# A change to a kernel

A Trainium2 kernel in raw Bass. Each change is traced through the code before it is run; then its result is given, and at the end why.

## The inputs

From the reference program:

~~~python
kernel_name = 'mk_recurrent_d1_jaxref_r4_699e76'
~~~

The reference program's inputs, by name, type and shape:

~~~text
L0_attn_x: float32 [4, 512, 512]
L0_attn_wq: float32 [2048, 512]
L0_attn_wk: float32 [512, 512]
L0_attn_wv: float32 [512, 512]
L0_attn_wo: float32 [512, 2048]
L0_ffn_gate_w: float32 [512, 1536]
L0_ffn_up_w: float32 [512, 1536]
L0_ffn_down_w: float32 [1536, 512]
L0_ffn_gate_scale: float32 [1536]
L0_ffn_up_scale: float32 [1536]
L0_ffn_down_scale: float32 [512]
~~~

## The kernel

This version passes the check below. Parts that the changes do not touch are left out, as marked.

~~~python
from contextlib import ExitStack
import concourse.bass as bass
from concourse import mybir
F32 = mybir.dt.float32
F32R = mybir.dt.float32r
I32 = mybir.dt.int32
ALU = mybir.AluOpType
ACT = mybir.ActivationFunctionType
P = 128
NB, S, D = 4, 512, 512
H, HKV, DH = 16, 4, 128
FF = 1536
EPS = 1e-5
KT = D // P
TT = S // P
MT = FF // P
NG = HKV
# ... lines 18 to 31 stand in the diff
PARTS = 3
NPARTS = MT * PARTS
WRING = 6
MRING = 3
MLEAD = MRING - 1
LN_AT = {(0, m): TT + m // 3 for m in (2, 5, 8, 10)} | {(1, m): 2 * TT + m for m in range(2 * TT)}
TRING = 3
QK = 1 + HG
# ... lines 40 to 46 stand in the diff
        def sb(name, shape, dt=F32, scope=ctx):
            return scope.enter_context(nc.sbuf_tensor(name, shape, dt))
# ... lines 49 to 54 stand in the diff
        x_sb = sb("x_sb", [P, 2, TT, D], scope=early)
        magic = sb("magic", [P, MRING, KT * P], scope=early)
        early_end = nc.sbuf_base
        early.close()
        aw = sb("aw", [P, 2, PT, KT, P], F32R)
        rope = sb("rope", [P, 2, S])
        assert nc.sbuf_base >= early_end
        mlp = ExitStack()
        xn123 = sb("xn123", [P, NB - 1, 2, KT, S], F32R, scope=mlp)
        gu_w = sb("gu_w", [P, MT, 3, KT, P], F32R, scope=mlp)
        fz = sb("fz", [P, 2, S], scope=mlp)
        fsplit = sb("fsplit", [P, FRING, 2, S], F32R, scope=mlp)
        gout = sb("gout", [P, KT, S], scope=mlp)
        scale_sb = sb("scale_sb", [P, 2 * MT + KT], scope=mlp)
        stats = sb("stats", [P, TT, 6], scope=mlp)
        mv = sb("mv", [P, TT, 2], scope=mlp)
        rs = sb("rs", [P, 6, TT], scope=mlp)
        rstd = sb("rstd", [P, NB, TT], scope=mlp)
        nmr = sb("nmr", [P, NB, TT], scope=mlp)
# ... lines 74 to 99 stand in the diff
            return xn123[:, tb - 1, part, k, :]
        x0_in = [sem(f"x0_in{i}") for i in range(TT)]; x_in = [sem("x_in0"), sem("x_in1")]; w_in = [sem(f"w_in{i}") for i in range(WRING)]; const_in = sem("const_in"); ident_sem = sem("ident_sem")
        stats_d = sem("stats_d"); var_d = sem("var_d"); pow_c = sem("pow_c"); pow_d = sem("pow_d"); newton = sem("newton")
        rstd_d = sem("rstd_d")
        normed = sem("normed"); ln_t = sem("ln_t"); ln_hi = sem("ln_hi"); ln_lo = sem("ln_lo")
        k_exp = sem("k_exp"); k_made = sem("k_made"); k_added = sem("k_added"); w_ready = sem("w_ready")
        gu_done = sem("gu_done"); silu_d = sem("silu_d"); f_d = sem("f_d"); f_hi = sem("f_hi"); f_lo = sem("f_lo")
# ... lines 107 to 118 stand in the diff
        def ln_ps(i):
            return down_ps[i] if i < TT else bank[7]
        def run_steps(eng, step):
            def group(g, final):
                step(g * NB, g, 0, start=True, final=final)
                with eng.Fori(1, NB - 1) as b:
                    step(b + g * NB, g, b, final=final)
                step(g * NB + (NB - 1), g, NB - 1, edge=not final, final=final, last=final)
            with eng.Fori(0, NG - 1) as g:
                group(g, False)
            group(NG - 1, True)
        @block.sync
        def _(sp):
            def load_x(tb):
                sp.dma_start(x_sb[:, tb % 2], x_nat[tb]).then_inc(x_in[tb % 2], 16)
            def load_w(q):
                if q >= WRING:
                    sp.wait_ge(w_ready, q - WRING + 1)
                sp.dma_start(stage[:, q % WRING, :], mlp_w[q // PARTS, :, q % PARTS, :]).then_inc(w_in[q % WRING], 16)
            def spill_xn(tb):
                sp.wait_ge(ln_lo, TT * (tb + 1))
                src = xn0[:] if tb == 0 else xn123[:, tb - 1]
                sp.dma_start(xn_dram[tb], src.bitcast(F32)).then_inc(xn_out, 16)
            def store_gates(tb):
                for d in range(KT):
                    sp.wait_ge(gate_d, tb * KT + d + 1)
                    sp.dma_start(g_dram[d, :, bass.ts(tb, S)], gout[:, d, :]).then_inc(gate_out, 16)
            for j in range(TT):
                sp.dma_start(x_sb[:, 0, j, :], x_nat[0, :, j, :]).then_inc(x0_in[j], 16)
            sp.dma_start(ident[:], ident_in).then_inc(ident_sem, 16)
# ... lines 149 to 154 stand in the diff
                if q == 8:
                    sp.wait_ge(ln_t, TT)
                    load_x(2)
                if q == 10:
                    spill_xn(0)
            spill_xn(1)
            load_x(3)
# ... lines 162 to 167 stand in the diff
            load_aw(0)
            sp.dma_start(rope[:], rope_tab).then_inc(rope_in, 16)
            store_gates(1)
# ... lines 171 to 181 stand in the diff
            def load_fin(b, u):
                sp.dma_start(fin_in[:, u % FINR, 0, :], x_t[u, :, bass.ts(b, S)]).then_inc(fin_ld[u % FINR], 16)
                sp.dma_start(fin_in[:, u % FINR, 1, :], g_dram[u, :, bass.ts(b, S)]).then_inc(fin_ld[u % FINR], 16)
            def group(g, final):
# ... lines 186 to 194 stand in the diff
                        sp.wait_ge(ow_lo, g * HG + HG)
                        sp.dma_start(stage[:], attn_w[g + 1]).then_inc(aw_in, 16)
                    if b == NB - 1 and not final:
                        sp.wait_ge(aw_lo, g * PT + 2 * PT)
                        sp.dma_start(stage[:, 0:HG, :], out_w[g + 1]).then_inc(ow_in, 16)
                    if not (final and b >= NB - 2):
                        load_xn(n + 1, (b + 2) % NB)
                    if final:
                        for u in range(KT):
                            sp.wait_ge(fin_d, b * KT + u + 1)
                            sp.dma_start(out[u, :, bass.ts(b, S)], fin[:, u % 2, :]).then_inc(stored[u % 2], 16)
                            if u + FINR < KT:
                                load_fin(b, u + FINR)
# ... lines 208 to 211 left out
            for parity in range(2):
                sp.wait_ge(stored[parity], 8 * KT * NB)
        @block.scalar
        def _(act):
# ... lines 216 to 220 left out
            def norm_hi(i):
# ... lines 222 to 224 left out
                act.copy(dst, ln_ps(i)[:].rearrange("p (k c) -> p k c", k=KT)).then_inc(ln_hi, 1)
            def silu_gate(tb, m):
                act.wait_ge(gu_done, tb * (2 * MT) + 2 * m + 1)
                if m >= 2 or not (isinstance(tb, int) and tb == 0):
                    act.wait_ge(f_lo, tb * MT + m - 1)
                act.activation(fz[:, m % 2, :], gu_ps[(2 * m) % 3][:], ACT.Silu,
                               scale=scale_sb[:, m:m + 1]).then_inc(silu_d, 1)
            def fuse_hi(tb, m):
                act.wait_ge(f_d, tb * MT + m + 1)
                if m >= FRING or not (isinstance(tb, int) and tb == 0):
                    act.wait_ge(down_d, tb * MT + m - FRING + 1)
                act.copy(fsplit[:, m % FRING, 0, :], fz[:, m % 2, :]).then_inc(f_hi, 1)
            def gates(tb):
                act.wait_ge(down_d, tb * MT + MT)
                if not (isinstance(tb, int) and tb == 0):
                    act.wait_ge(gate_out, tb * (16 * KT))
                for d in range(KT):
                    act.activation(gout[:, d, :], down_ps[d][:], ACT.Silu,
                                   scale=scale_sb[:, 2 * MT + d:2 * MT + d + 1]).then_inc(gate_d, 1)
# ... lines 244 to 259 left out
            def aw_split_hi(g, t):
                act.wait_ge(aw_in, g * 16 + 16)
                act.copy(aw[:, 0, t, :, :], stage[:, t, :]).then_inc(aw_hi, 1)
            def ow_split_hi(g, h):
                act.wait_ge(ow_in, g * 16 + 16)
                if h == 0:
                    if_later(act, g, lambda: act.wait_ge(out_d, g * (NB * KT)))
                act.copy(ow[:, 0, h, :], stage[:, h, :]).then_inc(ow_hi, 1)
            with act.Fori(2, NB) as tb:
                for m in range(MT):
                    silu_gate(tb, m)
                    fuse_hi(tb, m)
                    if m == FLAG - 1:
                        gates(tb - 1)
            for t in range(2):
                aw_split_hi(0, t)
# ... lines 276 to 281 stand in the diff
                act.wait_ge(qk_sum, n * QK + r + 1)
                if not first:
                    act.wait_ge(score_d, n * NBL)
                dst = k_r[:, 0, :] if r == 0 else q_r[:, 0, r - 1, :]
                act.copy(dst, rot1[:, r % RRING, :]).then_inc(qk_hi, 1)
            def turn(n, r):
                first = isinstance(n, int) and n == 0
# ... lines 289 to 291 left out
                if r >= RRING:
                    act.wait_ge(qk_sum, n * QK + r - RRING + 1)
                elif r == 0 and not first:
                    act.wait_ge(qk_sum, n * QK)
                act.copy(rot2[0:ROT, r % RRING, :], ps[ROT:, :])
                act.copy(rot2[ROT:, r % RRING, :], ps[0:ROT, :]).then_inc(turned, 1)
            def copy_vt(n):
                act.wait_ge(proj_d, n * PT + 2)
                if not (isinstance(n, int) and n == 0):
                    act.wait_ge(vt_d, n)
                act.copy(vt_sb[:], proj_ps[1][:]).then_inc(vt_copied, 1)
# ... lines 303 to 310 stand in the diff
                    for other in beside.get(r, ()):
                        other()
                    turn(n, r)
# ... lines 314 to 360 stand in the diff
            def mean_var(tb):
                if tb >= 1:
                    dve.wait_ge(x_in[tb % 2], 16 * ((tb + 1) // 2))
                if tb >= 1:
                    dve.wait_ge(rstd_d, tb)
# ... lines 366 to 374 left out
            def inv_std(tb):
                dve.wait_ge(pow_d, tb + 1)
                c = 9 * tb + 4
                dve.tensor_tensor(rs[:, 3, :], rs[:, 2, :], rs[:, 2, :], ALU.mult).then_inc(newton, 1)
                dve.wait_ge(newton, c + 1)
                dve.tensor_tensor(rs[:, 4, :], rs[:, 3, :], rs[:, 0, :], ALU.mult).then_inc(newton, 1)
                dve.wait_ge(newton, c + 2)
                dve.tensor_scalar(rs[:, 5, :], rs[:, 4, :], -0.5, 1.5, ALU.mult, ALU.add).then_inc(newton, 1)
                dve.wait_ge(newton, c + 3)
                dve.tensor_tensor(rstd[:, tb, :], rs[:, 5, :], rs[:, 2, :], ALU.mult).then_inc(newton, 1)
                dve.wait_ge(newton, c + 4)
                dve.tensor_tensor(rs[:, 3, :], mv[:, :, 0], rstd[:, tb, :], ALU.mult).then_inc(newton, 1)
                dve.wait_ge(newton, c + 5)
                dve.tensor_scalar(nmr[:, tb, :], rs[:, 3, :], -1.0, None, ALU.mult).then_inc(rstd_d, 1)
            def norm_lo(i):
# ... lines 390 to 394 left out
                dve.tensor_tensor(lo, ln_ps(i)[:].rearrange("p (k c) -> p k c", k=KT), hi.bitcast(F32),
                                  ALU.subtract).then_inc(ln_lo, 1)
            def w_magic(q):
# ... lines 398 to 403 left out
                dve.tensor_scalar(magic[:, q % MRING, :], magic[:, q % MRING, :], F8_SCALE, F8_FLOOR,
                                  ALU.mult, ALU.max).then_inc(k_made, 1)
            def w_round(q):
                dve.wait_ge(k_added, q + 1)
                dve.tensor_tensor(gu_w[:, q // PARTS, q % PARTS, :, :],
                                  stage[:, q % WRING, :].rearrange("p (k c) -> p k c", k=KT),
                                  magic[:, q % MRING, :].rearrange("p (k c) -> p k c", k=KT),
                                  ALU.subtract).then_inc(w_ready, 1)
            def fuse(tb, m):
                dve.wait_ge(gu_done, tb * (2 * MT) + 2 * m + 2)
                dve.wait_ge(silu_d, tb * MT + m + 1)
                dve.scalar_tensor_tensor(out=fz[:, m % 2, :], in0=gu_ps[(2 * m + 1) % 3][:],
                                         scalar=scale_sb[:, MT + m:MT + m + 1], in1=fz[:, m % 2, :],
                                         op0=ALU.mult, op1=ALU.mult).then_inc(f_d, 1)
# ... lines 418 to 445 left out
            def aw_split_lo(g, t):
                dve.wait_ge(aw_hi, g * PT + t + 1)
                dve.tensor_tensor(aw[:, 1, t, :, :],
                                  stage[:, t, :].rearrange("p (k c) -> p k c", k=KT),
                                  aw[:, 0, t, :, :].bitcast(F32), ALU.subtract).then_inc(aw_lo, 1)
            def ow_split_lo(g, h):
                dve.wait_ge(ow_hi, g * HG + h + 1)
                dve.tensor_tensor(ow[:, 1, h, :], stage[:, h, :], ow[:, 0, h, :].bitcast(F32),
                                  ALU.subtract).then_inc(ow_lo, 1)
            with dve.Fori(2, NB) as tb:
                for m in range(MT):
                    fuse(tb, m)
            for t in range(PT):
                aw_split_lo(0, t)
# ... lines 460 to 473 stand in the diff
            def qk_rest(n, r):
                dve.wait_ge(qk_hi, n * QK + r + 1)
                dst, hi = (k_r[:, 1, :], k_r[:, 0, :]) if r == 0 else (q_r[:, 1, r - 1, :], q_r[:, 0, r - 1, :])
                dve.tensor_tensor(dst, rot1[:, r % RRING, :], hi.bitcast(F32), ALU.subtract).then_inc(qk_lo, 1)
            def v_rest(n):
# ... lines 479 to 506 stand in the diff
            def finish(n, b, u):
                accumulate(n, b, u)
                dve.wait_ge(acc_d, n * KT + KT + u + 1)
                loads = len(range(u % FINR, KT, FINR))
                dve.wait_ge(fin_ld[u % FINR], b * (32 * loads) + (u // FINR + 1) * 32)
                dve.tensor_tensor(fin_in[:, u % FINR, 1, :], acc[:, b, u, :], fin_in[:, u % FINR, 1, :],
                                  ALU.mult).then_inc(fin_p, 1)
# ... lines 514 to 516 left out
                else:
                    if_later(dve, b, lambda: dve.wait_ge(stored[u % 2], b * (KT // 2) * 16))
                dve.tensor_tensor(fin[:, u % 2, :], fin_in[:, u % FINR, 1, :], fin_in[:, u % FINR, 0, :],
                                  ALU.add).then_inc(fin_d, 1)
            def step(n, g, b, start=False, edge=False, final=False, last=False):
                for t in range(HEAD, NBL):
# ... lines 523 to 547 stand in the diff
                        finish(n, b, u)
# ... lines 549 to 556 stand in the diff
            dve.sem_inc(acc_d, KT)
            run_steps(dve, step)
        @block.gpsimd
        def _(pool):
            pool.memset(rs[:, 1, :], -0.5).then_inc(pow_c, 1)
# ... lines 562 to 571 left out
            def fuse_rest(tb, m):
                pool.wait_ge(f_hi, tb * MT + m + 1)
                pool.tensor_tensor(fsplit[:, m % FRING, 1, :], fz[:, m % 2, :], fsplit[:, m % FRING, 0, :].bitcast(F32),
                                   ALU.subtract).then_inc(f_lo, 1)
# ... lines 576 to 578 left out
            for tb in range(2):
                for m in range(MT):
# ... lines 581 to 585 left out
                    if (tb, m) in ((0, 10), (1, 1)):
                        power(2 + tb)
                    fuse_rest(tb, m)
            with pool.Fori(2, NB) as tb:
                for m in range(MT):
# ... lines 591 to 616 stand in the diff
            def products(dst, pairs, start=True, stop=True):
                for x, (a, b) in enumerate(pairs):
                    last = pe.matmul(dst, a, b, start=start and x == 0, stop=stop and x == len(pairs) - 1)
                return last
            def ln_transpose(i):
# ... lines 622 to 624 left out
                for k in range(KT):
                    last = pe.transpose(ln_ps(i)[:, bass.ts(k, P)], x_sb[:, i // TT % 2, i % TT, bass.ts(k, P)], ident[:])
                last.then_inc(ln_t, 1)
            def gate_up(tb, m, s):
                q = 2 * m + s
                first = isinstance(tb, int) and tb == 0
                if not first or q >= 3:
                    was = q - 3
                    pe.wait_ge(f_d if was % 2 else silu_d, tb * MT + was // 2 + 1)
                products(gu_ps[q % 3][:], [(gu_w[:, m, s, k, :], xn_tb(tb, part, k))
                                           for part in range(2) for k in range(KT)]).then_inc(gu_done, 1)
            def down(tb, m):
                pe.wait_ge(f_lo, tb * MT + m + 1)
# ... lines 638 to 643 left out
                for d in range(KT):
                    last = products(down_ps[d][:], [(gu_w[:, m, 2, d, :], fsplit[:, m % FRING, part, :]) for part in range(2)],
                                    start=(m == 0), stop=(m == MT - 1))
                last.then_inc(down_d, 1)
# ... lines 648 to 666 left out
            with pe.Fori(2, NB) as tb:
                for m in range(MT):
# ... lines 669 to 672 left out
                    else:
                        down(tb - 1, m - FLAG + MT)
            SPLIT = [(0, 0), (0, 1), (1, 0)]
            def project(n, tile, g_edge=None):
                first = isinstance(n, int) and n == 0
                if g_edge is not None:
                    pe.wait_ge(aw_lo, g_edge * PT + tile + 1)
                if tile == 0 and not first:
                    pe.wait_ge(xn_in, n * 16)
# ... lines 682 to 688 stand in the diff
                                            for a, c in SPLIT for k in range(KT)]).then_inc(proj_d, 1)
# ... lines 690 to 725 stand in the diff
                elif u == 1:
                    if not last:
                        pe.wait_ge(rot_d, n * QK + QK + 2)
                elif u == 2:
                    if not last:
                        pe.wait_ge(rot_d, n * QK + 2 * QK)
                else:
                    pe.wait_ge(acc_d, n * KT + KT + 1)
                products(out_ps[u][:], [(ow[:, a, h, bass.ts(u, P)], o_r[:, c, h, :])
                                        for h in range(HG) for a, c in SPLIT]).then_inc(out_d, 1)
            def step(n, g, b, start=False, edge=False, final=False, last=False):
                g_edge = g + 1 if edge else None
                for t in range(HEAD, NBL + LAG):
                    if t < NBL:
                        scores(n, t)
                    if t == NBL and not last:
                        project(n + 1, 0, g_edge)
# ... lines 743 to 754 stand in the diff
            pe.wait_ge(f_d, NB * MT - 1)
            down(NB - 1, MT - 2)
            project(0, 0, 0)
            down(NB - 1, MT - 1)
            pe.wait_ge(silu_d, NB * MT)
            pe.wait_ge(f_d, NB * MT)
# ... lines 761 to 766 stand in the diff
def if_later(eng, n, wait):
    if not isinstance(n, int) or n > 0:
        wait()
def _constants():
    import numpy as np
    f = np.float32
    inv = f(1.0) / np.power(f(10000.0), np.arange(0, DH, 2, dtype=f) / f(DH)).astype(f)
    angle = (np.arange(S, dtype=f)[:, None] * inv[None, :]).astype(f).T.astype(np.float64)
    cos, sin = np.cos(angle), np.sin(angle)
# ... lines 776 to 785 stand in the diff
    import concourse.bacc as bacc
    from concourse.bass_utils import run_bass_kernel_spmd
    c = np.ascontiguousarray
    x = np.asarray(L0_attn_x)
    x_nat = c(x.reshape(NB, TT, P, D).transpose(0, 2, 1, 3))
    x_t = c(x.reshape(NB * S, KT, P).transpose(1, 2, 0))
    wq = np.asarray(L0_attn_wq).reshape(NG, HG, DH, KT, P)
    wk = np.asarray(L0_attn_wk).reshape(NG, 1, DH, KT, P)
    wv = np.asarray(L0_attn_wv).reshape(NG, 1, DH, KT, P)
    attn_w = c(np.concatenate([wk, wv, wq], axis=1).transpose(0, 4, 1, 3, 2).reshape(NG, P, PT, KT * P))
    out_w = c(np.asarray(L0_attn_wo).reshape(D, NG, HG, P).transpose(1, 3, 2, 0))
    gu = [np.asarray(w).reshape(KT, P, MT, P).transpose(2, 1, 0, 3) for w in (L0_ffn_gate_w, L0_ffn_up_w)]
    dw = np.asarray(L0_ffn_down_w).reshape(MT, P, KT, P)
# ... lines 799 to 807 stand in the diff
    attention_mlp_kernel(nc, *args, out)
    r = run_bass_kernel_spmd(nc, [{f"in_{k}": a for k, a in arrays.items()}], core_ids=[0])
    got = r.results[0]["out_t"]
    return got.reshape(D, NB, S).transpose(1, 2, 0)
~~~

## The check

Each version is built for the chip and then run in the instruction-level simulator with its race detector on. The run must end, and the outputs must be finite and agree with the reference within bounds. A version can fail by a data race, a semaphore race, a deadlock, NaN or inf, wrong values, a read of memory that it has not written, or a refusal by the build. The simulator fills memory that was never written with NaN and refuses most reads of bytes that still belong to an earlier tile. The race detector takes semaphore waits and drains, with what follows from them, as order. Queue order serves between TensorE's matmuls and transposes, except in the row-tile case below; on another engine it does not order a compute instruction's write after an earlier compute instruction's read, whatever the distance. It also counts as data races, when nothing orders them, two engines on one PSUM bank and 32-partition quadrant, reads included; two matmuls from different row tiles of one tiling mode into one bank and quadrant; and two Pool instructions in which different Q7 cores both read or both write the same 16 partitions, the cores being counted from each operand's start partition. A wait on an engine's compute instruction covers its earlier compute instructions. Most reads of SBUF or PSUM bytes last written under another tensor's name are refused, padding included.

## Change 1, to the kernel above

~~~diff
--- before.py
+++ after.py
@@ -18,14 +18,24 @@
 HG = H // HKV
 PT = 2 + HG
 ROT = DH // 2
-BLOCKS = [(i, j) for i in range(TT) for j in range(i + 1)]
+HALF = S // 2
+BLOCKS = [(3, 0, HG, 3, 1), (2, 0, 2, 2, 2), (2, 2, 2, 2, 2), (0, 0, HG, 1, 1), (1, 0, HG, 1, 1), (0, 0, HG, 0, 1)]
 NBL = len(BLOCKS)
-LAST = [max(t for t, (i, _) in enumerate(BLOCKS) if i == q) for q in range(TT)]
+OTILES = [(slice(0, 2), slice(HALF, S)), (slice(2, 4), slice(HALF, S)),
+          (slice(0, HG), slice(P, 2 * P)), (slice(0, HG), slice(0, P))]
+ODONE = [1, 2, 4, 5]
+OF_BLOCK = [None, 0, 1, 2, 2, 3]
+NOT = len(OTILES)
 LAG = 3
-SRING = 4
+VD = HALF // P
+QD = HG // 2
+SC = VD + QD
+NEL = SC + NBL
+NDEC = VD + NBL
+SRING = 5
 HEAD = 3
 RRING = 3
-AW_AT = (3, 5, 7, 9)
+AW_AT = (3, 4, 5)
 FINR = 3
 FLAG = 2
 FRING = FLAG + 1
@@ -40,7 +50,7 @@
 EXP_MASK = 0x7F800000
 F8_SCALE = 1.5 * 2.0**20
 F8_FLOOR = 1.5 * 2.0**14
-def attention_mlp_kernel(nc, x_nat, x_t, attn_w, out_w, mlp_w, scales, rope_tab, decay_tab, ident_in, out):
+def attention_mlp_kernel(nc, x_nat, x_t, attn_w, out_w, mlp_w, scales, rope_tab, decay_tab, q_decay_tab, k_decay_tab, ident_in, out):
     ctx = ExitStack()
     with ctx:
         sem = lambda name: ctx.enter_context(nc.semaphore(name))
@@ -49,6 +59,7 @@
         xn_dram = nc.dram_tensor("xn_split", (NB, P, 2, KT, S), F32, kind="Internal").ap()
         g_dram = nc.dram_tensor("mlp_gate", (KT, P, NB * S), F32, kind="Internal").ap()
         ident = sb("ident", [P, P])
+        k_decay = sb("k_decay", [P, NG, VD, HG])
         xn0 = sb("xn0", [P, 2, KT, S], F32R)
         stage = sb("stage", [P, WRING, KT * P])
         early = ExitStack()
@@ -74,26 +85,30 @@
         mlp.close()
         q_r = sb("q_r", [P, 2, HG, S], F32R)
         k_r = sb("k_r", [P, 2, S], F32R)
+        kn_r = sb("kn_r", [P, 2, VD, DH], F32R)
         v_r = sb("v_r", [P, 2, TT, DH], F32R)
+        st_r = sb("st_r", [P, 2, HG, DH], F32R)
         ow = sb("ow", [P, 2, HG, D], F32R)
-        s_sb = sb("s_sb", [P, TRING, HG, P])
         vt_sb = sb("vt_sb", [P, S])
+        d_sb = sb("d_sb", [P, SRING, S])
+        d_r = sb("d_r", [P, SRING, 2, S], F32R)
+        o_r = sb("o_r", [P, 2, HG, S], F32R)
         acc = sb("acc", [P, NB, KT, S])
-        o_r = sb("o_r", [P, 2, HG, S], F32R)
-        s_r = sb("s_r", [P, SRING, 2, HG, P], F32R)
-        decay = sb("decay", [P, TT, HG, P])
+        decay = sb("decay", [P, HG, 2, P])
         rot1 = sb("rot1", [P, RRING, S])
         rot2 = sb("rot2", [P, RRING, S])
-        fin_in = sb("fin_in", [P, FINR, 2, S])
+        q_decay = sb("q_decay", [P, HG, HALF])
         fin = sb("fin", [P, 2, S])
+        fin_in = stage[:].rearrange("p (r t) s -> p r t s", t=2)
         bank = [ctx.enter_context(nc.psum_tensor(f"bank{i}", [P, 512], F32)) for i in range(8)]
         down_ps = bank[0:4]
         gu_ps = bank[4:7]
         sc_ps = bank[0:3]
-        o_ps = [bank[3], bank[6]]
+        o_ps = [bank[3], bank[6], bank[7], bank[3]]
+        inter_ps = o_ps[0:2]
         proj_ps = [bank[4], bank[5], bank[0], bank[1], bank[2], bank[4]]
         out_ps = [bank[5], bank[0], bank[4], bank[5]]
-        vt_ps = bank[7]
+        vt_ps, kt_ps, st_ps = bank[6], bank[7], bank[3]
         def xn_tb(tb, part, k):
             if isinstance(tb, int) and tb == 0:
                 return xn0[:, part, k, :]
@@ -107,12 +122,14 @@
         down_d = sem("down_d"); gate_d = sem("gate_d"); gate_out = sem("gate_out"); xn_out = sem("xn_out")
         aw_in = sem("aw_in"); aw_hi = sem("aw_hi"); aw_lo = sem("aw_lo")
         ow_in = sem("ow_in"); ow_hi = sem("ow_hi"); ow_lo = sem("ow_lo")
-        rope_in = sem("rope_in"); decay_in = sem("decay_in"); xn_in = sem("xn_in")
+        rope_in = sem("rope_in"); decay_in = sem("decay_in"); k_decay_in = sem("k_decay_in"); xn_in = sem("xn_in")
         zeroed = sem("zeroed")
         proj_d = sem("proj_d"); turned = sem("turned"); rot_d = sem("rot_d"); qk_sum = sem("qk_sum"); qk_hi = sem("qk_hi"); qk_lo = sem("qk_lo")
         vt_copied = sem("vt_copied"); vt_d = sem("vt_d"); v_hi = sem("v_hi"); v_lo = sem("v_lo")
-        score_d = sem("score_d"); decayed = sem("decayed"); s_hi = sem("s_hi"); s_lo = sem("s_lo")
-        pv_d = sem("pv_d"); o_hi = sem("o_hi"); o_lo = sem("o_lo")
+        kt_d = sem("kt_d"); kn_hi = sem("kn_hi"); kn_lo = sem("kn_lo")
+        st_hi = sem("st_hi"); st_lo = sem("st_lo");
+        score_d = sem("score_d"); decayed = sem("decayed"); q_decayed = sem("q_decayed"); d_hi = sem("d_hi"); d_lo = sem("d_lo")
+        d_used = sem("d_used"); o_hi = sem("o_hi"); o_lo = sem("o_lo")
         out_d = sem("out_d"); acc_d = sem("acc_d")
         fin_ld = [sem(f"fin_ld{i}") for i in range(FINR)]; fin_p = sem("fin_p"); fin_d = sem("fin_d"); stored = [sem("stored0"), sem("stored1")]
         block = ctx.enter_context(nc.Block())
@@ -149,6 +166,7 @@
             for q in range(3):
                 load_w(q)
             sp.dma_start(scale_sb[:], scales).then_inc(const_in, 16)
+            sp.dma_start(k_decay[:], k_decay_tab).then_inc(k_decay_in, 16)
             load_x(1)
             for q in range(3, NPARTS):
                 load_w(q)
@@ -162,6 +180,9 @@
             spill_xn(2)
             store_gates(0)
             spill_xn(3)
+            def load_decay(g):
+                sp.dma_start(decay[:], decay_tab[g]).then_inc(decay_in, 16)
+                sp.dma_start(q_decay[:], q_decay_tab[g]).then_inc(decay_in, 16)
             def load_aw(g):
                 sp.dma_start(stage[:], attn_w[g]).then_inc(aw_in, 16)
             sp.wait_ge(w_ready, NPARTS)
@@ -171,11 +192,11 @@
             with sp.Fori(2, NB) as tb:
                 store_gates(tb)
             sp.wait_ge(down_d, NB * MT)
-            sp.dma_start(decay[:], decay_tab[0]).then_inc(decay_in, 16)
+            sp.wait_ge(gate_out, 16 * KT * NB)
+            load_decay(0)
             sp.wait_ge(aw_lo, PT)
             sp.dma_start(stage[:, 0:HG, :], out_w[0]).then_inc(ow_in, 16)
             sp.wait_ge(xn_out, 16 * NB)
-            sp.wait_ge(gate_out, 16 * KT * NB)
             def load_xn(n, b):
                 sp.wait_ge(proj_d, n * PT + PT)
                 sp.dma_start(xn0[:].bitcast(F32), xn_dram[b]).then_inc(xn_in, 16)
@@ -186,9 +207,11 @@
                 for b in range(NB):
                     n = g * NB + b
                     if b == NB - 1 and not final:
-                        sp.wait_ge(decayed, n * NBL + NBL)
-                        sp.dma_start(decay[:], decay_tab[g + 1]).then_inc(decay_in, 16)
+                        sp.wait_ge(decayed, n * NDEC + NDEC)
+                        load_decay(g + 1)
                     if final:
+                        if b == 0:
+                            sp.wait_ge(ow_lo, g * HG + HG)
                         for u in range(FINR):
                             load_fin(b, u)
                     if b == 0 and not final:
@@ -276,6 +299,7 @@
             gates(NB - 1)
             for t in range(2, PT):
                 aw_split_hi(0, t)
+            act.wait_ge(down_d, NB * MT)
             act.wait_ge(xn_out, 16 * NB)
             def qk_round(n, r):
                 first = isinstance(n, int) and n == 0
@@ -303,8 +327,24 @@
             def v_round(n):
                 act.wait_ge(vt_d, n + 1)
                 if not (isinstance(n, int) and n == 0):
-                    act.wait_ge(pv_d, n * NBL)
+                    act.wait_ge(d_used, n * NEL)
                 act.copy(v_r[:, 0, :, :], vt_ps[:].rearrange("p (t e) -> p t e", t=TT)).then_inc(v_hi, 1)
+            def kn_round(n):
+                act.wait_ge(kt_d, n + 1)
+                act.copy(kn_r[:, 0, :, :], kt_ps[:, 0:HALF].rearrange("p (t e) -> p t e", t=VD)).then_inc(kn_hi, 1)
+            def st_round(n):
+                act.wait_ge(d_used, n * NEL + VD)
+                act.copy(st_r[:, 0, :, :], st_ps[:].rearrange("p (h e) -> p h e", h=HG)).then_inc(st_hi, 1)
+            def decayed_round(n, e):
+                if VD <= e < SC:
+                    act.wait_ge(q_decayed, n * HG + 2 * (e - VD) + 2)
+                else:
+                    act.wait_ge(decayed, n * NDEC + (e if e < VD else e - QD) + 1)
+                if e >= SRING:
+                    act.wait_ge(d_used, n * NEL + e - SRING + 1)
+                else:
+                    if_later(act, n, lambda: act.wait_ge(d_used, n * NEL + (e - SRING + 1)))
+                act.copy(d_r[:, e % SRING, 0, :], d_sb[:, e % SRING, :]).then_inc(d_hi, 1)
             def projections(n, beside={}):
                 copy_vt(n)
                 for r in range(1, QK):
@@ -314,47 +354,45 @@
                     qk_round(n, r - 1)
                     if r == 2:
                         v_round(n)
+                        kn_round(n)
+                    if r == 3:
+                        for e in range(VD):
+                            decayed_round(n, e)
+                decayed_round(n, VD)
                 qk_round(n, QK - 1)
+                decayed_round(n, VD + 1)
+                st_round(n)
             def o_round(n, i):
-                act.wait_ge(pv_d, n * NBL + LAST[i] + 1)
+                act.wait_ge(d_used, n * NEL + SC + ODONE[i] + 1)
                 if not (isinstance(n, int) and n == 0) and i == 0:
                     act.wait_ge(out_d, n * KT)
-                act.copy(o_r[:, 0, :, bass.ts(i, P)],
-                         o_ps[i % 2][:].rearrange("p (h c) -> p h c", h=HG)).then_inc(o_hi, 1)
-            def score_round(n, t):
-                act.wait_ge(decayed, n * NBL + t + 1)
-                if t >= SRING:
-                    act.wait_ge(pv_d, n * NBL + t - SRING + 1)
-                elif t == 0:
-                    if_later(act, n, lambda: act.wait_ge(pv_d, n * NBL))
-                act.copy(s_r[:, t % SRING, 0, :, :], s_sb[:, t % TRING, :, :]).then_inc(s_hi, 1)
+                hs, qs = OTILES[i]
+                act.copy(o_r[:, 0, hs, qs], o_ps[i][:].rearrange("p (h c) -> p h c", h=hs.stop - hs.start)).then_inc(o_hi, 1)
             def step(n, g, b, start=False, edge=False, final=False, last=False):
                 for t in range(HEAD, NBL):
-                    score_round(n, t)
+                    decayed_round(n, SC + t)
                     if edge and t in AW_AT:
                         aw_split_hi(g + 1, AW_AT.index(t))
-                    for i in range(TT):
-                        if t == LAST[i] + LAG + 1:
-                            o_round(n, i)
+                for i in range(2):
+                    o_round(n, i)
                 if not last:
                     turn(n + 1, 0)
-                for i in range(TT):
-                    if LAST[i] + LAG + 1 >= NBL:
-                        o_round(n, i)
+                for i in range(2, NOT):
+                    o_round(n, i)
                 if last:
                     return
                 beside = {}
                 if edge:
-                    beside = {r: [lambda t=t: aw_split_hi(g + 1, t)] for r, t in ((1, 4), (2, 5))}
+                    beside = {r: [lambda t=t: aw_split_hi(g + 1, t)] for r, t in ((1, 3), (2, 4), (3, 5))}
                 if start:
                     beside = {r: [lambda h=r - 1: ow_split_hi(g, h)] for r in range(1, QK)}
                 projections(n + 1, beside)
                 for t in range(HEAD):
-                    score_round(n + 1, t)
+                    decayed_round(n + 1, SC + t)
             turn(0, 0)
             projections(0)
             for t in range(HEAD):
-                score_round(0, t)
+                decayed_round(0, SC + t)
             run_steps(act, step)
         @block.vector
         def _(dve):
@@ -460,14 +498,20 @@
             dve.wait_ge(down_d, NB * MT)
             dve.wait_ge(xn_out, 16 * NB)
             dve.wait_ge(rope_in, 16)
+            dve.wait_ge(k_decay_in, 16)
             def rotate(n, r):
                 first = isinstance(n, int) and n == 0
                 tile = 0 if r == 0 else r + 1
                 dve.wait_ge(turned, n * QK + r + 1)
                 if r >= RRING:
                     dve.wait_ge(qk_lo, n * QK + r - RRING + 1)
+                    if r == RRING:
+                        dve.wait_ge(kt_d, n + 1)
+                    else:
+                        dve.wait_ge(q_decayed, n * HG + r - RRING)
                 elif r == 0 and not first:
                     dve.wait_ge(qk_lo, n * QK)
+                    dve.wait_ge(q_decayed, n * HG)
                 dve.tensor_tensor(rot1[:, r % RRING, :], proj_ps[tile][:], rope[:, 0, :], ALU.mult)
                 dve.tensor_tensor(rot2[:, r % RRING, :], rot2[:, r % RRING, :], rope[:, 1, :],
                                   ALU.mult).then_inc(rot_d, 1)
@@ -479,28 +523,60 @@
                 dve.wait_ge(v_hi, n + 1)
                 dve.tensor_tensor(v_r[:, 1, :, :], vt_ps[:].rearrange("p (t e) -> p t e", t=TT),
                                   v_r[:, 0, :, :].bitcast(F32), ALU.subtract).then_inc(v_lo, 1)
-            def projections(n, beside={}):
+            def v_decay(n, g, j):
+                if_later(dve, n, lambda: dve.wait_ge(d_lo, n * NEL + (j - SRING + 1)))
+                dve.tensor_tensor(d_sb[:, j, :].rearrange("p (h e) -> p h e", h=HG),
+                                  vt_ps[:, bass.ts(j, P)].unsqueeze(1).broadcast_to([P, HG, DH]),
+                                  k_decay[:, g, j, :].unsqueeze(2).broadcast_to([P, HG, DH]), ALU.mult).then_inc(decayed, 1)
+            def q_decay_head(n, h):
+                e = VD + h // 2
+                if h % 2 == 0:
+                    if_later(dve, n, lambda: dve.wait_ge(d_lo, n * NEL + (e - SRING + 1)))
+                dve.tensor_tensor(d_sb[:, e, bass.ts(h % 2, HALF)], rot1[:, (h + 1) % RRING, HALF:S],
+                                  q_decay[:, h, :], ALU.mult).then_inc(q_decayed, 1)
+            def kn_rest(n):
+                dve.wait_ge(kn_hi, n + 1)
+                dve.tensor_tensor(kn_r[:, 1, :, :], kt_ps[:, 0:HALF].rearrange("p (t e) -> p t e", t=VD),
+                                  kn_r[:, 0, :, :].bitcast(F32), ALU.subtract).then_inc(kn_lo, 1)
+            def st_rest(n):
+                dve.wait_ge(st_hi, n + 1)
+                dve.tensor_tensor(st_r[:, 1, :, :], st_ps[:].rearrange("p (h e) -> p h e", h=HG),
+                                  st_r[:, 0, :, :].bitcast(F32), ALU.subtract).then_inc(st_lo, 1)
+            def projections(n, g, tables=None, beside={}):
                 for r in range(1, QK):
+                    if r == 2:
+                        if tables is not None:
+                            dve.wait_ge(decay_in, tables * 32 + 32)
                     for other in beside.get(r, ()):
                         other()
                     rotate(n, r)
                     qk_rest(n, r - 1)
                     if r == 2:
                         v_rest(n)
+                        for j in range(VD):
+                            v_decay(n, g, j)
+                        kn_rest(n)
+                    if r >= 2:
+                        q_decay_head(n, r - 2)
                 qk_rest(n, QK - 1)
+                q_decay_head(n, HG - 1)
+                st_rest(n)
             def decay_block(n, t):
-                i, j = BLOCKS[t]
+                j, h0, nh, i0, ni = BLOCKS[t]
+                e = SC + t
                 dve.wait_ge(score_d, n * NBL + t + 1)
-                if t >= TRING:
-                    dve.wait_ge(s_lo, n * NBL + t - TRING + 1)
-                elif t == 0:
-                    if_later(dve, n, lambda: dve.wait_ge(s_lo, n * NBL))
-                dve.tensor_tensor(s_sb[:, t % TRING, :, :], sc_ps[t % TRING][:].rearrange("p (h c) -> p h c", h=HG),
-                                  decay[:, i - j, :, :], ALU.mult).then_inc(decayed, 1)
+                if e >= SRING:
+                    dve.wait_ge(d_lo, n * NEL + e - SRING + 1)
+                else:
+                    if_later(dve, n, lambda: dve.wait_ge(d_lo, n * NEL + (e - SRING + 1)))
+                by_head = lambda ap: ap.rearrange("p (h i c) -> p h i c", h=nh, i=ni)
+                dve.tensor_tensor(by_head(d_sb[:, e % SRING, :]), by_head(sc_ps[t % TRING][:]),
+                                  decay[:, h0:h0 + nh, i0 - j:i0 - j + ni, :], ALU.mult).then_inc(decayed, 1)
             def o_rest(n, i):
-                dve.wait_ge(o_hi, n * TT + i + 1)
-                dve.tensor_tensor(o_r[:, 1, :, bass.ts(i, P)], o_ps[i % 2][:].rearrange("p (h c) -> p h c", h=HG),
-                                  o_r[:, 0, :, bass.ts(i, P)].bitcast(F32), ALU.subtract).then_inc(o_lo, 1)
+                dve.wait_ge(o_hi, n * NOT + i + 1)
+                hs, qs = OTILES[i]
+                dve.tensor_tensor(o_r[:, 1, hs, qs], o_ps[i][:].rearrange("p (h c) -> p h c", h=hs.stop - hs.start),
+                                  o_r[:, 0, hs, qs].bitcast(F32), ALU.subtract).then_inc(o_lo, 1)
             def accumulate(n, b, u):
                 dve.wait_ge(out_d, n * KT + u + 1)
                 dve.tensor_tensor(acc[:, b, u, :], out_ps[u][:], acc[:, b, u, :], ALU.add).then_inc(acc_d, 1)
@@ -523,25 +599,21 @@
                     decay_block(n, t)
                     if edge and t in AW_AT:
                         aw_split_lo(g + 1, AW_AT.index(t))
-                    for i in range(TT):
-                        if t == LAST[i] + LAG + 1:
-                            o_rest(n, i)
+                for i in range(2):
+                    o_rest(n, i)
                 if not last:
                     rotate(n + 1, 0)
-                for i in range(TT):
-                    if LAST[i] + LAG + 1 >= NBL:
-                        o_rest(n, i)
+                for i in range(2, NOT):
+                    o_rest(n, i)
                 if not last:
                     beside = {}
                     if edge:
-                        beside = {r: [lambda t=t: aw_split_lo(g + 1, t)] for r, t in ((1, 4), (2, 5))}
+                        beside = {r: [lambda t=t: aw_split_lo(g + 1, t)] for r, t in ((1, 3), (2, 4), (3, 5))}
                     if start:
                         beside = {r: [lambda h=r - 1: ow_split_lo(g, h)] for r in range(1, QK)}
-                    projections(n + 1, beside)
+                    projections(n + 1, g + 1 if edge else g, g + 1 if edge else None, beside)
                 for u in range(KT):
                     if u == KT - 1 and not last:
-                        if edge:
-                            dve.wait_ge(decay_in, g * 16 + 32)
                         for t in range(HEAD):
                             decay_block(n + 1, t)
                     if final:
@@ -549,8 +621,7 @@
                     else:
                         accumulate(n, b, u)
             rotate(0, 0)
-            projections(0)
-            dve.wait_ge(decay_in, 16)
+            projections(0, 0, 0)
             for t in range(HEAD):
                 decay_block(0, t)
             dve.wait_ge(zeroed, 1)
@@ -591,26 +662,31 @@
                     fuse_rest(tb, m)
             pool.wait_ge(down_d, NB * MT)
             pool.memset(acc[:], 0.0).then_inc(zeroed, 1)
+            def decayed_rest(n, e):
+                pool.wait_ge(d_hi, n * NEL + e + 1)
+                pool.tensor_tensor(d_r[:, e % SRING, 1, :], d_sb[:, e % SRING, :],
+                                   d_r[:, e % SRING, 0, :].bitcast(F32), ALU.subtract).then_inc(d_lo, 1)
             def projections(n):
                 for r in range(QK):
                     pool.wait_ge(rot_d, n * QK + r + 1)
                     pool.tensor_tensor(rot1[:, r % RRING, :], rot1[:, r % RRING, :], rot2[:, r % RRING, :],
                                        ALU.add).then_inc(qk_sum, 1)
-            def score_rest(n, t):
-                pool.wait_ge(s_hi, n * NBL + t + 1)
-                pool.tensor_tensor(s_r[:, t % SRING, 1, :, :], s_sb[:, t % TRING, :, :],
-                                   s_r[:, t % SRING, 0, :, :].bitcast(F32), ALU.subtract).then_inc(s_lo, 1)
+                    if r == 3:
+                        for e in range(VD):
+                            decayed_rest(n, e)
+                for e in range(VD, SC):
+                    decayed_rest(n, e)
             def step(n, g, b, start=False, edge=False, final=False, last=False):
                 for t in range(HEAD, NBL):
-                    score_rest(n, t)
+                    decayed_rest(n, SC + t)
                 if last:
                     return
                 projections(n + 1)
                 for t in range(HEAD):
-                    score_rest(n + 1, t)
+                    decayed_rest(n + 1, SC + t)
             projections(0)
             for t in range(HEAD):
-                score_rest(0, t)
+                decayed_rest(0, SC + t)
             run_steps(pool, step)
         @block.tensor
         def _(pe):
@@ -682,7 +758,7 @@
                 if tile < 2 and not first:
                     pe.wait_ge(acc_d, (n - 1) * KT + 3 + tile)
                 elif 2 <= tile < PT - 1 and not first:
-                    pe.wait_ge(decayed, n * NBL)
+                    pe.wait_ge(decayed, n * NDEC)
                 elif tile == PT - 1:
                     pe.wait_ge(rot_d, n * QK + 1)
                 products(proj_ps[tile][:], [(aw[:, a, tile, k, :], xn0[:, c, k, :])
@@ -690,36 +766,67 @@
             def transpose_v(n):
                 pe.wait_ge(vt_copied, n + 1)
                 if not (isinstance(n, int) and n == 0):
-                    pe.wait_ge(v_lo, n)
+                    pe.wait_ge(o_lo, (n - 1) * NOT + 2)
                 for j in range(TT):
                     last = pe.transpose(vt_ps[:, bass.ts(j, P)], vt_sb[:, bass.ts(j, P)], ident[:])
                 last.then_inc(vt_d, 1)
-            def projections(n, g_edge=None, skip_first=False):
+            def transpose_k(n):
+                pe.wait_ge(qk_sum, n * QK + 1)
+                if not (isinstance(n, int) and n == 0):
+                    pe.wait_ge(o_lo, (n - 1) * NOT + 3)
+                for j in range(VD):
+                    last = pe.transpose(kt_ps[:, bass.ts(j, P)], rot1[:, 0, bass.ts(j, P)], ident[:])
+                last.then_inc(kt_d, 1)
+            def state(n):
+                pe.wait_ge(kn_lo, n + 1)
+                if_later(pe, n, lambda: pe.wait_ge(o_lo, n * NOT))
+                for j in range(VD):
+                    pe.wait_ge(d_lo, n * NEL + j + 1)
+                    products(st_ps[:], [(kn_r[:, a, j, :], d_r[:, j, c, :]) for a, c in SPLIT],
+                                    start=(j == 0), stop=(j == VD - 1)).then_inc(d_used, 1)
+            def inter(n):
+                pe.wait_ge(st_lo, n + 1)
+                pe.wait_ge(decayed, n * NDEC + VD)
+                for x in range(QD):
+                    pe.wait_ge(d_lo, n * NEL + VD + x + 1)
+                    tile = inter_ps[x][:].rearrange("p (h c) -> p h c", h=2)
+                    for h in range(2):
+                        last = products(tile[:, h, :], [(st_r[:, a, 2 * x + h, :], d_r[:, VD + x, c, bass.ts(h, HALF)])
+                                                        for a, c in SPLIT], start=(h == 0), stop=False)
+                    last.then_inc(d_used, 1)
+            def projections(n, g_edge=None, skip_first=1):
                 for tile in range(skip_first, PT):
                     project(n, tile, g_edge)
                     if tile == 3:
                         transpose_v(n)
+                        transpose_k(n)
+                state(n)
             def scores(n, t):
-                i, j = BLOCKS[t]
+                j, h0, nh, i0, ni = BLOCKS[t]
                 if t >= TRING:
-                    pe.wait_ge(decayed, n * NBL + t - TRING + 1)
+                    pe.wait_ge(decayed, n * NDEC + VD + t - TRING + 1)
                 elif t == 0:
                     pe.wait_ge(qk_lo, n * QK + QK)
                     if_later(pe, n, lambda: pe.wait_ge(acc_d, n * KT + 2))
-                products(sc_ps[t % TRING][:], [(k_r[:, a, bass.ts(j, P)], q_r[:, c, :, bass.ts(i, P)])
+                products(sc_ps[t % TRING][:], [(k_r[:, a, bass.ts(j, P)], q_r[:, c, h0:h0 + nh, i0 * P:(i0 + ni) * P])
                                                for a, c in SPLIT]).then_inc(score_d, 1)
             def times_v(n, t):
-                i, j = BLOCKS[t]
+                j, h0, nh, i0, ni = BLOCKS[t]
+                e = SC + t
+                pairs = lambda cols: [(v_r[:, a, j, :], d_r[:, e % SRING, c, cols]) for a, c in SPLIT]
                 if t == 0:
                     pe.wait_ge(v_lo, n + 1)
-                if j == 0:
-                    if i >= 2:
-                        pe.wait_ge(o_lo, n * TT + i - 1)
-                    elif i == 0:
-                        if_later(pe, n, lambda: pe.wait_ge(o_lo, n * TT))
-                pe.wait_ge(s_lo, n * NBL + t + 1)
-                products(o_ps[i % 2][:], [(v_r[:, a, j, :], s_r[:, t % SRING, c, :, :]) for a, c in SPLIT],
-                         start=(j == 0), stop=(j == i)).then_inc(pv_d, 1)
+                if t == NBL - 1:
+                    pe.wait_ge(o_lo, n * NOT + 1)
+                pe.wait_ge(d_lo, n * NEL + e + 1)
+                if t == 0:
+                    for x in range(2):
+                        tile = o_ps[x][:].rearrange("p (h c) -> p h c", h=2)[:, :, P:HALF]
+                        last = products(tile, pairs(slice(x * HALF, (x + 1) * HALF)), start=False, stop=False)
+                    last.then_inc(d_used, 1)
+                else:
+                    x = OF_BLOCK[t]
+                    products(o_ps[x][:], pairs(slice(0, S)), start=t in (3, 5), stop=t in ODONE).then_inc(d_used, 1)
             def out_projection(n, g, u, last):
                 if u == 0:
                     pe.wait_ge(acc_d, n * KT + KT) if last else pe.wait_ge(vt_copied, n + 2)
@@ -743,12 +850,13 @@
                     if t >= LAG:
                         times_v(n, t - LAG)
                 if not last:
-                    projections(n + 1, g_edge, skip_first=True)
-                pe.wait_ge(o_lo, n * TT + TT)
+                    projections(n + 1, g_edge)
+                pe.wait_ge(o_lo, n * NOT + NOT)
                 if start:
                     pe.wait_ge(ow_lo, g * HG + HG)
                 for u in range(KT):
                     if u == KT - 1 and not last:
+                        inter(n + 1)
                         for t in range(HEAD):
                             scores(n + 1, t)
                     out_projection(n, g, u, last)
@@ -761,6 +869,7 @@
             project(0, 1, 0)
             pe.wait_ge(gate_d, NB * KT)
             projections(0, 0, skip_first=2)
+            inter(0)
             for t in range(HEAD):
                 scores(0, t)
             run_steps(pe, step)
@@ -776,10 +885,14 @@
     rope = np.stack([np.concatenate([cos, cos]), np.concatenate([-sin, sin])], axis=1).astype(f)
     lam = np.exp2(-8.0 * np.arange(1, H + 1, dtype=np.float64) / H)
     j = np.arange(P)[:, None, None]
-    dist = P * np.arange(TT)[None, :, None] + np.arange(P)[None, None, :] - j
+    dist = P * np.arange(2)[None, :, None] + np.arange(P)[None, None, :] - j
     table = np.where(dist >= 0, np.exp(-lam[:, None, None, None] * np.maximum(dist, 0)), 0.0)
-    decay = table.reshape(NG, HG, P, TT, P).transpose(0, 2, 3, 1, 4).astype(f)
-    return rope, np.ascontiguousarray(decay), np.eye(P, dtype=f)
+    decay = table.reshape(NG, HG, P, 2, P).transpose(0, 2, 1, 3, 4).astype(f)
+    q_decay = np.exp(-lam[:, None] * np.arange(1, HALF + 1)).reshape(NG, 1, HG, HALF)
+    q_decay = np.broadcast_to(q_decay, (NG, P, HG, HALF)).astype(f)
+    k_decay = np.exp(-lam[:, None] * np.arange(HALF - 1, -1, -1)).reshape(NG, HG, VD, P).transpose(3, 0, 2, 1).astype(f)
+    c = np.ascontiguousarray
+    return rope, c(decay), c(q_decay), c(k_decay), np.eye(P, dtype=f)
 def kernel(L0_attn_x, L0_attn_wq, L0_attn_wk, L0_attn_wv, L0_attn_wo, L0_ffn_gate_w, L0_ffn_up_w, L0_ffn_down_w,
            L0_ffn_gate_scale, L0_ffn_up_scale, L0_ffn_down_scale):
     import numpy as np
@@ -799,9 +912,9 @@
     mlp_w = c(np.stack(gu + [dw], axis=2).reshape(MT, P, PARTS, KT * P))
     scales = c(np.concatenate([np.asarray(L0_ffn_gate_scale).reshape(MT, P), np.asarray(L0_ffn_up_scale).reshape(MT, P),
                                np.asarray(L0_ffn_down_scale).reshape(KT, P)]).T)
-    rope, decay, ident = _constants()
+    rope, decay, q_decay, k_decay, ident = _constants()
     arrays = {"x_nat": x_nat, "x_t": x_t, "attn_w": attn_w, "out_w": out_w, "mlp_w": mlp_w, "scales": scales,
-              "rope": rope, "decay": decay, "ident": ident}
+              "rope": rope, "decay": decay, "q_decay": q_decay, "k_decay": k_decay, "ident": ident}
     nc = bacc.Bacc("TRN2", target_bir_lowering=False, num_devices=1)
     args = [nc.dram_tensor(f"in_{k}", a.shape, F32, kind="ExternalInput").ap() for k, a in arrays.items()]
     out = nc.dram_tensor("out_t", (KT, P, NB * S), F32, kind="ExternalOutput").ap()
~~~

### Trace

**1. Inventory of the hunks.**
- Constants: six blocks with head and query ranges, OTILES/ODONE, VD=2, QD=2, SC=4, NEL=10, NDEC=8, SRING=5, AW_AT of three.
- Signature and host: two new tables, shorter `decay`.
- SBUF: adds `k_decay`, `kn_r`, `st_r`, `d_sb`, `d_r`, `q_decay`. Drops `s_sb`, `s_r` and its own `fin_in`, which becomes a view of `stage`. Moves `o_r`, `acc`, `rot1`, `rot2`.
- PSUM: `o_ps` on banks 3, 6, 7, 3; `vt_ps` 6, `kt_ps` 7, `st_ps` 3.
- Semaphores: `kt_d`, `kn_*`, `st_*`, `q_decayed`, `d_*`, `k_decay_in`.
- SP: `load_decay` (32 per group), the `gate_out` wait moved up, `ow_lo` before `load_fin`.
- ScalarE: a `down_d` wait, new rounds. VectorE: decays and remainders. Pool: `decayed_rest`. TensorE: `transpose_k`, `state`, `inter`, new `times_v`.

**2. Does SBUF still fit?** Growth is 45184 − 43008 = 2176 bytes.
The fixed part is ident 512 + k_decay 128 + xn0 16384 + stage 12288 + aw 24576 + rope 4096 = 57984.
The attention part is q_r 16384, k_r 4096, kn_r 2048, v_r 4096, st_r 4096, ow 16384, vt_sb 2048, d_sb 10240, d_r 20480, o_r 16384, acc 32768, decay 4096, rot1 6144, rot2 6144, q_decay 4096, fin 4096 = 153600.
The total is 211584. The Trainium skill's SBUF page gives about 208 KiB usable. It fits by about 1,200.

**3. Which MLP bytes does each attention tensor now cover?** Both sets start at 57984, after `mlp.close()`. Offsets from there:
- MLP: xn123 [0, 49152), gu_w [49152, 122880), fz [122880, 126976), fsplit [126976, 139264), gout [139264, 147456), scales and statistics to 147936.
- Attention: acc [96256, 129024), decay [129024, 133120), rot1 [133120, 139264), rot2 [139264, 145408), q_decay [145408, 149504), fin after it.

So `rot2` now lies on `gout`. In the old order rot1 was [122880, 129024) and rot2 [129024, 135168), over fz and fsplit; only `fin_in` [135168, 147456) touched gout.

**4. Is the first write of `rot2` ordered after the last reads of `gout`?** The readers are SP's stores: `sp.dma_start(g_dram[d, :, bass.ts(tb, S)], gout[:, d, :]).then_inc(gate_out, 16)`. For tb=3 each starts on `gate_d >= 3*4+d+1` and is finished only when `gate_out` counts it, 256 in all.

The writer is ScalarE's `turn(0, 0)`: `act.copy(rot2[0:ROT, r % RRING, :], ps[ROT:, :])`, r=0, bytes [139264, 141312), exactly `gout[:, 0, :]`.

ScalarE's order is: `gates(NB - 1)`, `aw_split_hi(0, t)` for t=2..5, `act.wait_ge(down_d, NB * MT)`, `act.wait_ge(xn_out, 16 * NB)`, `turn(0, 0)`. Inside `gates(3)` the wait is `gate_out >= 3*64 = 192`, which covers tb 0..2 only. `down_d >= 48` was already met in `gates(3)`. `xn_out >= 64` counts the spills of xn, which SP issued long before. `aw_in` is the weight load.

Three lines of `turn` are left out, so its own wait is not shown; the producer of its PSUM input is `project(0, 0, 0)`, issued before `down(NB - 1, MT - 1)`.

**5. Can the order come round another engine?** SP's `sp.wait_ge(gate_out, 16 * KT * NB)` comes before `load_decay(0)`, so `decay_in` carries it. VectorE waits on `decay_in` only at r=2 of `projections(0, 0, 0)`, after `rotate(0, 0)`. SP's later increments (`ow_in`, `xn_in`) are not needed by `turn(0, 0)`.

TensorE's `pe.wait_ge(gate_d, NB * KT)` says that gout was written, not that the stores have read it. `project(0, 0, 0)` precedes even that and takes xn0 without `xn_in` for n=0.

VectorE's `rotate(0, 0)` also writes rot2 slot 0, behind `turned`, `down_d`, `xn_out`, `rope_in`, `k_decay_in`; none of these carries tb=3's stores.

The DMA page says that the completion semaphore is the order a DMA has. No printed wait gives it here. The store of d=0 and the copy into rot2 slot 0 are an unordered read and write. Slots 1 and 2 (gout d=1, 2) have the same shape in `turn(0, 1)` and `turn(0, 2)`, unless a later chain reaches them.

**6. Do the other overlays close?** `q_decay` covers the gout tail and the scales: SP's own `gate_out >= 256` precedes `load_decay(0)`. `decay` is on fsplit: `down_d`. `acc` covers gu_w, fz and the fsplit head: Pool's `down_d >= 48`. rot1: VectorE's `down_d`. These hold.

**7. `fin_in` on `stage`.** Its last other readers are the final group's `ow_split`, and `sp.wait_ge(ow_lo, g * HG + HG)` stands before `load_fin`. Those splits are in projections of step b=0, whose xn was requested one step earlier, so SP does not block them. It closes.

**8. Rings.** NEL=10 is a multiple of SRING=5, so slots agree across n. `d_sb` reuse waits on `d_lo` at e−4, `d_r` on `d_used` at e−4. At r=3 rot1 slot 0 is reused after `kt_d`; at r=4 slot 1 after `q_decayed >= n*4+1`, which is head 0's reader. Fine.

**9. PSUM.** `transpose_v` into bank 6 waits on o_lo of tile 1, `transpose_k` into bank 7 on tile 2, `state` into bank 3 on all four. `inter` waits for `st_lo` and for `decayed >= n*8+2`, so v_decay has finished reading bank 6. In `inter`, start=(h==0) clears the bank's bits and h=1 overwrites its own columns; t=0, t=1 and t=2 then add. The last block reuses bank 3 after `o_lo >= n*4+1`. This agrees with the PSUM page's first idiom.

**10. Decay loads.** Each group adds 32; `tables * 32 + 32` needs both DMAs. The next load waits on `decayed >= n*8+8`, and that VectorE wait also covers the earlier q_decay reads. It holds.

**11. Forecast.** Build, space, ring counts and banks trace through. The fault met first is `rot2` slot 0 written by ScalarE while the tb=3 store of `gout[:, 0, :]` may still be reading the same bytes, with no printed wait on `gate_out >= 256` in between. The only reservation is the three unseen lines of `turn`. A data race is expected.

Verdict before the run: it fails with a data race (chance of passing: 10 in 100).

### Result

The version failed with a data race.

~~~text
RaceCondition: Single-core race (core 0)
WRITE(rot2) without proper synchronization with prior op WRITE(gout) which is Activation instruction #143, but this WRITE is only synchronized with Activation instructions through #141.
Prior Instruction I-713 : ACT Activation wait:S[gate_out]>=192 out=[dt.float32@gout_set:[[2048, 128], [1, 512]]] in=[dt.float32@bank0_set:[[512, 128], [1, 512]], 0, dt.float32@scale_sb_set+24:[[28, 128], [1, 1]], 0] func=ActivationFunctionType.Silu  update:S[gate_d]++1
Current Instruction I-728 : ACT TensorCopy wait:S[proj_d]>=1 out=[dt.float32@rot2_set:[[1536, 64], [1, 512]]] in=[dt.float32@bank4_set+32768:[[512, 64], [1, 512]]] 
~~~

## Trying a fix

Steps 4 and 5 found this overlay. I-713 is the d=0 gate write of tb=3 (its wait is 192); I-728 is the rot2 copy, covered through Activation #141, short of #143. ScalarE needs `gate_out >= 256`, which covers gate writes and their stores for all three slots.

~~~diff
--- before.py
+++ after.py
@@ -302,4 +302,5 @@
             act.wait_ge(down_d, NB * MT)
             act.wait_ge(xn_out, 16 * NB)
+            act.wait_ge(gate_out, 16 * KT * NB)
             def qk_round(n, r):
                 first = isinstance(n, int) and n == 0
~~~

The wait counts all sixteen stores, each issued behind `gate_d`, so both the writes and the reads of `gout` precede every `turn`. VectorE's first `rot2` write follows through `turned`. SP's stores need nothing that ScalarE does later, so no deadlock arises, and no bytes are added. The remaining risk is a second fault hidden by this early one, in the new rings or bank sharing; those recount cleanly on the printed lines. Chance of passing: 82 in 100.

The patched version passed the check.

The run bears out the cause, and the patch cures the fault; the patched version was not run on a chip. The first words of the cause need a correction: "found this overlay" belongs to step 3, while steps 4 and 5 found the missing order. ScalarE gives up any overlap of its first `turn` with the last stores, the d=3 store included, whose bytes `rot2` does not touch.

## Why change 1 failed

The message shows that, for the checker, ScalarE's queue order did not order these two writes of its own to the same bytes. Before the change only `fin_in` covered `gout`, and SP filled it behind its own `sp.wait_ge(gate_out, 16 * KT * NB)`.

A chip could be harmed too: the tb=3 store may still read those bytes, and by the Trainium skill's DMA page only its completion semaphore gives order. How often it would lose is not run.

The trace in hindsight. The forecast was right. Steps 3 to 5 decided it. Step 11 is false in "The fault met first is `rot2` slot 0 written by ScalarE while the tb=3 store": the checker met ScalarE's own earlier write of `gout`. The store's read is unordered by the same missing wait, and the message does not name it. The trace never weighed the write after write on one engine. Step 4 left open the three unseen lines of `turn`; the message shows the `proj_d` wait on the first copy. The space sum of 211584 recounts. Slots 1 and 2 of step 5 are not settled by the message; the wait in the patched version stands before all three slots.

To carry over. When a change moves or resizes tensors that reuse the bytes of a closed scope, recompute the overlay and, for each first writer, find the wait or chain of waits that puts it after the last writes and reads of the old bytes, by DMAs and by engines, its own included.
